# A change to a kernel

A Trainium2 kernel in Tile. Each change is traced through the code before it is run; then its result is given, and at the end why.

## The inputs

From the reference program:

~~~python
kernel_name = 'mk_seq_preln_d1_jaxref_r4_c6da50'
_drawn_inputs = setup_inputs
def setup_inputs(seed: int=0):
    np.random.seed(seed)
    _w = jnp.asarray
    def _L0_attn_setup():
        import jax, jax.numpy as jnp
        import numpy as np
        B, T, D = (4, 1024, 256)
        HD = 64
        H = D // HD
        C = 64
        key = jax.random.key(seed)
        k1, k2, k3 = jax.random.split(key, 3)
        out = jax.random.normal(k1, (B, T, D), jnp.float32)
        W_write = jax.random.normal(k2, (D, D), jnp.float32) * 0.03
        W_read = jax.random.normal(k3, (D, D), jnp.float32) * 0.03
        decay = jnp.full((H,), 4.6, jnp.float32)
        log_alpha = jnp.log(jnp.full((H,), 0.03, jnp.float32))
        return {'out': out, 'W_write': W_write, 'W_read': W_read, 'decay': decay, 'log_alpha': log_alpha}
    _L0_attn_in = _L0_attn_setup()
    def _L0_ffn_setup():
        import jax, jax.numpy as jnp
        import numpy as np
        NUM_EXPERTS = 8
        TOP_K = 2
        key = jax.random.key(seed)
        ks = jax.random.split(key, 6)
        B, S, D, F = (2, 512, 256, 1024)
        E = NUM_EXPERTS
        sd = 1.0 / np.sqrt(D)
        sf = 1.0 / np.sqrt(F)
        return {'x': jax.random.normal(ks[0], (B, S, D), dtype=jnp.float32), 'gate_w': jax.random.normal(ks[1], (E, D), dtype=jnp.float32) * sd, 'w1': jax.random.uniform(ks[2], (F, E, D), dtype=jnp.float32, minval=-sd, maxval=sd), 'b1': jax.random.uniform(ks[3], (E, F), dtype=jnp.float32, minval=-sd, maxval=sd), 'w2': jax.random.uniform(ks[4], (D, E, F), dtype=jnp.float32, minval=-sf, maxval=sf), 'b2': jax.random.uniform(ks[5], (E, D), dtype=jnp.float32, minval=-sf, maxval=sf)}
    _L0_ffn_in = _L0_ffn_setup()
    _d = {'L0_attn_out': _L0_attn_in['out'], 'L0_attn_W_write': _L0_attn_in['W_write'], 'L0_attn_W_read': _L0_attn_in['W_read'], 'L0_attn_decay': _L0_attn_in['decay'], 'L0_attn_log_alpha': _L0_attn_in['log_alpha'], 'L0_ffn_gate_w': _L0_ffn_in['gate_w'], 'L0_ffn_w1': _L0_ffn_in['w1'], 'L0_ffn_b1': _L0_ffn_in['b1'], 'L0_ffn_w2': _L0_ffn_in['w2'], 'L0_ffn_b2': _L0_ffn_in['b2']}
    _x0 = _d['L0_attn_out']
    _d['L0_attn_out'] = jax.random.normal(jax.random.fold_in(jax.random.key(seed), 1), (2, 2048, 256), dtype=_x0.dtype)
    del _x0
    return _d
def setup_inputs(seed=0):
    import zlib
    import numpy as np
    out = dict(_drawn_inputs(seed))
    spreads = {'L0_attn_decay': (4.599999904632568, 0.2), 'L0_attn_log_alpha': (-3.5065579414367676, 0.2)}
    factors = {'L0_ffn_b1': 8.0, 'L0_ffn_b2': 8.0}
    for name, (base, spread) in spreads.items():
        noise = np.random.default_rng([zlib.crc32(name.encode()), seed]).standard_normal(out[name].shape)
        drawn = base * np.exp(spread * noise) if base else spread * noise
        out[name] = jnp.asarray(drawn.astype(out[name].dtype))
    for name, factor in factors.items():
        out[name] = (out[name] * factor).astype(out[name].dtype)
    return out
~~~

## The kernel

This version passes the check below.

~~~python
from contextlib import ExitStack
import concourse.bass as bass
import concourse.tile as tile
from concourse import mybir
from concourse.ap import dram_disjoint_views
from concourse.bass import IndirectOffsetOnAxis, ds
from concourse.masks import make_identity
from concourse._compat import with_exitstack
F32 = mybir.dt.float32
I32 = mybir.dt.int32
AF = mybir.ActivationFunctionType
ALU = mybir.AluOpType
AX = mybir.AxisListType
PSUM = bass.MemoryType.PSUM
ENG = mybir.EngineType
P = 128
B, T, D = 2, 2048, 256
H, HD = 4, 64
E, F = 8, 1024
N = B * T
NC = T // P
G = 4
NG = N // (G * P)
FC = F // P
SB = 128
RB = N + SB
ROW = D + E + 1
DUMMY = E * RB
EPS = 1e-5
def full_by(q):
    return max(0, -(-(2 * G * P * (q + 1) - E * (SB - 1)) // SB))
EARLY = [0] + [full_by(q) - (full_by(q - 1) if q > 1 else 0) for q in range(1, NG - 1)]
NMAX = (2 * N + E * (SB - 1)) // SB - sum(EARLY)
NTILE = sum(EARLY) + NMAX
@with_exitstack
def block_kernel(
    ctx: ExitStack,
    tc: tile.TileContext,
    x: bass.AP,
    wwT: bass.AP,
    wrT: bass.AP,
    wr: bass.AP,
    decay: bass.AP,
    log_alpha: bass.AP,
    gateT: bass.AP,
    w1: bass.AP,
    b1: bass.AP,
    w2: bass.AP,
    b2: bass.AP,
    out: bass.AP,
    slots: bass.AP,
):
    nc = tc.nc
    keep = ctx.enter_context(tc.tile_pool(name="keep", bufs=1))
    grp = ctx.enter_context(tc.tile_pool(name="grp", bufs=2))
    chk = ctx.enter_context(tc.tile_pool(name="chk", bufs=2))
    sml = ctx.enter_context(tc.tile_pool(name="sml", bufs=2))
    tok = ctx.enter_context(tc.tile_pool(name="tok", bufs=3))
    ps_t = ctx.enter_context(tc.tile_pool(name="ps_t", bufs=1, space=PSUM))
    ps_m = ctx.enter_context(tc.tile_pool(name="ps_m", bufs=3, space=PSUM))
    ps_s = ctx.enter_context(tc.tile_pool(name="ps_s", bufs=1, space=PSUM))
    ps_y = ctx.enter_context(tc.tile_pool(name="ps_y", bufs=2, space=PSUM))
    def one(shape, dt, name):
        return keep.tile(shape, dt, name=name)
    w2_sb = one([P, E, FC * D], F32, "w2_sb")
    b1_sb = one([P, E, FC], F32, "b1_sb")
    def load_x(p):
        xin = chk.tile([P, B, D], F32, tag="xin", name=f"xin_{p}", bufs=3)
        nc.sync.dma_start(xin, x.rearrange("b t d -> t b d")[p * P : (p + 1) * P])
        return xin
    ctx.enter_context(tc.manual_schedule(engines={ENG.PE, ENG.DVE, ENG.Activation, ENG.Pool, ENG.SP}))
    wwg = one([P, 2, D + E], F32, "wwg")
    wrg = one([P, 2, D + E], F32, "wrg")
    dec = one([P, 6], F32, "dec")
    lal = one([P, 2], F32, "lal")
    wr_sb = one([P, 2, D], F32, "wr_sb")
    xins = {0: load_x(0)}
    nc.scalar.dma_start(dec, decay)
    nc.scalar.dma_start(lal, log_alpha)
    nc.sync.dma_start(wwg[:, :, :D], wwT.rearrange("(c p) o -> p c o", p=P))
    nc.scalar.dma_start(wwg[:, :, D:], gateT.rearrange("(c p) e -> p c e", p=P))
    xins[1] = load_x(1)
    nc.scalar.dma_start(wrg[:, :, :D], wrT.rearrange("(c p) o -> p c o", p=P))
    nc.scalar.dma_start(wr_sb, wr.rearrange("(c p) o -> p c o", p=P))
    def iota(t, pattern, base, step):
        nc.gpsimd.iota(t, pattern, base=base, channel_multiplier=step, allow_small_or_imprecise_dtypes=True)
        return t
    ident = one([P, P], F32, "ident")
    make_identity(nc, ident)
    expo = one([P, G], F32, "expo")
    nc.gpsimd.memset(expo, -0.5)
    age = iota(one([P, P], F32, "age"), [[1, P]], -1, -1)
    pos = iota(one([P, P], F32, "pos"), [[1, P]], 0, 0)
    left = iota(one([P, 1], F32, "left"), [[0, 1]], P - 1, -1)
    neg = one([P, 6], F32, "neg")
    nc.vector.tensor_scalar(neg, dec, -1.0, None, ALU.mult)
    mag = one([P, 6], F32, "mag")
    nc.vector.tensor_tensor(mag, dec, neg, ALU.max)
    lg = one([P, 6], F32, "lg")
    nc.scalar.activation(lg, mag, AF.Exp, scale=-1.0)
    alpha = one([P, 2], F32, "alpha")
    nc.scalar.activation(alpha, lal, AF.Exp)
    nc.vector.tensor_scalar(neg, neg, 0.0, None, ALU.max)
    nc.vector.tensor_scalar(age, age, 0.0, None, ALU.max)
    def decays():
        nc.vector.tensor_scalar(lg, lg, 1.0, None, ALU.add)
        nc.scalar.activation(lg, lg, AF.Ln)
        yield
        nc.vector.tensor_tensor(lg, lg, neg, ALU.add)
        nc.vector.tensor_scalar(lg, lg, -1.0, None, ALU.mult)
        nc.vector.tensor_scalar(g_w, lg[:, 0:H], left, None, ALU.mult)
        for h in range(H):
            nc.scalar.activation(dmask[:, h % 2, h // 2, :], age, AF.Exp, scale=lg[:, h : h + 1])
        dmask4 = dmask.rearrange("p j g c -> p (j g) c")
        nc.gpsimd.affine_select(
            out=dmask4, in_=dmask4, pattern=[[0, H], [1, P]], compare_op=ALU.is_gt,
            fill=0.0, base=0, channel_multiplier=-1,
        )
        nc.scalar.activation(g_w, g_w, AF.Exp)
        nc.scalar.activation(g_c, lg[:, 4:6], AF.Exp, scale=float(P))
        for hh in range(2):
            nc.scalar.activation(g_p[:, hh, :], pos, AF.Exp, scale=lg[:, 4 + hh : 5 + hh])
        yield
    dmask = one([P, 2, 2, P], F32, "dmask")
    g_p = one([P, 2, P], F32, "g_p")
    g_w = one([P, H], F32, "g_w")
    g_c = one([P, 2], F32, "g_c")
    ones = one([P, P], F32, "ones")
    before = one([P, P], F32, "before")
    state = one([P, B, 2, HD], F32, "state")
    pcol = one([P, 1], F32, "pcol")
    empty = one([P, ROW], F32, "empty")
    ebase, e_of, rank_e = one([P, E], F32, "ebase"), one([P, E], F32, "e_of"), one([P, E], F32, "rank_e")
    carry, taken = one([P, E], F32, "carry"), one([P, E], F32, "taken")
    jj = one([P, NMAX], F32, "jj")
    token = one([P, NC, B], F32, "token")
    not_over = one([P, E, E], F32, "not_over")
    base_e = one([P, G, E], F32, "base_e")
    def setup_rest():
        nc.gpsimd.memset(ones, 1.0)
        nc.gpsimd.memset(state, 0.0)
        iota(pcol, [[0, 1]], 0, 1)
        nc.gpsimd.memset(empty, 0.0)
        nc.gpsimd.tensor_scalar(empty[:, ROW - 1 : ROW], pcol, float(N), None, ALU.add)
        nc.scalar.dma_start(slots[DUMMY : DUMMY + SB, :], empty)
        nc.scalar.dma_start(out[N : N + SB, :], empty[:, :D])
        nc.gpsimd.memset(before, 1.0)
        nc.gpsimd.affine_select(
            out=before, in_=before, pattern=[[1, P]], compare_op=ALU.is_gt,
            fill=0.0, base=0, channel_multiplier=-1,
        )
        iota(ebase, [[RB, E]], 0, 0)
        iota(e_of, [[1, E]], 0, 0)
        iota(rank_e, [[-1, E]], E, 0)
        nc.gpsimd.tensor_copy(carry, ebase)
        nc.gpsimd.tensor_copy(taken, ebase)
        iota(jj, [[1, NMAX]], 0, 0)
        iota(token, [[P, NC], [T, B]], 0, 1)
        nc.gpsimd.memset(not_over, 1.0)
        nc.gpsimd.affine_select(
            out=not_over, in_=not_over, pattern=[[1, E], [-1, E]], compare_op=ALU.is_ge,
            fill=0.0, base=0, channel_multiplier=0,
        )
        nc.gpsimd.memset(base_e, 2.718281828459045)
        nc.scalar.dma_start(b1_sb, b1)
    slot_views = iter(dram_disjoint_views(slots, 2 * N // P + E + NTILE))
    out_views = iter(dram_disjoint_views(out, NC + NTILE))
    def behind(ins, names):
        for name in names:
            tc.add_manual_dep(
                ins.ins, name, mybir.DependencyInfo(mybir.DependencyClass.Sync, mybir.DependencyReason.DATA),
                reason="rows in DRAM",
            )
    def up_to(q, writes):
        mine = [name for group, name in writes if group <= q]
        writes[:] = [w for w in writes if w[0] > q]
        return mine
    def wide(t, k):
        return t.unsqueeze(2).to_broadcast([P, t.shape[1], k])
    def by_e(t, n):
        return t.unsqueeze(1).to_broadcast([P, n, t.shape[1]])
    def rstd_of(var, n, name):
        ve = sml.tile([P, n], F32, tag=f"ve{n}", name=f"ve_{name}")
        nc.vector.tensor_scalar(ve, var, EPS, None, ALU.add)
        r = sml.tile([P, n], F32, tag=f"rstd{n}", name=f"rstd_{name}")
        nc.gpsimd.tensor_tensor(r, ve, expo[:, :n], ALU.pow)
        return ve, r
    def shift_of(mean, r, n, name):
        nm = sml.tile([P, n], F32, tag=f"shift{n}", name=f"shift_{name}")
        nc.vector.scalar_tensor_tensor(nm, mean, -1.0, r, ALU.mult, ALU.mult)
        return nm
    gsum = one([P, E], F32, "gsum")
    ys, wks, yTs, x1s, ups, stats2, rgs, wkgs = {}, {}, {}, {}, {}, {}, {}, {}
    shifts, decayed, vs, rdTs, means = {}, {}, {}, {}, {}
    EASY = 8
    BUSY = 8
    LATE = 6
    mark = {}
    landing = []
    def group_tiles(q):
        if q not in x1s:
            x1s[q] = grp.tile([P, G, D + E], F32, tag="x1", name=f"x1_{q}")
            stats2[q] = grp.tile([P, G, 2], F32, tag="mv2", name=f"mv2_{q}")
            means[q] = grp.tile([P, G], F32, tag="mean1", name=f"mean1_{q}")
        return x1s[q], stats2[q]
    def norm_stats(p):
        xin = xins[p]
        st = sml.tile([P, B, 6], F32, tag="st", name=f"st_{p}")
        mv = sml.tile([P, B, 2], F32, tag="mv", name=f"mv_{p}", bufs=3)
        for b in range(B):
            nc.vector.bn_stats(st[:, b, :], xin[:, b, :])
            nc.vector.bn_aggr(mv[:, b, :], st[:, b, :])
        ups[p] = (mv, *rstd_of(mv[:, :, 1], B, f"a{p}"))
    def norm(p):
        xin = xins[p]
        mv, ve, rstd = ups[p]
        shift = shift_of(mv[:, :, 0], rstd, B, f"a{p}")
        ups[p] = (mv, ve, rstd, shift)
        up = sml.tile([P, B], F32, tag="up", name=f"up_{p}")
        nc.vector.tensor_scalar(up, rstd, 1.0, None, ALU.add)
        shifts[p] = (shift, up)
        if p < EASY:
            normed(p)
    def normed(p):
        xin, (mv, ve, rstd, shift) = xins[p], ups[p]
        ups[p] = (mv, ve, rstd)
        y = chk.tile([P, B, D], F32, tag="y", name=f"y_{p}", bufs=3)
        for b in range(B):
            if 0 < p < EASY:
                nc.scalar.activation(
                    y[:, b, :], xin[:, b, :], AF.Identity, bias=shift[:, b : b + 1], scale=rstd[:, b : b + 1]
                )
            else:
                nc.vector.tensor_scalar(
                    y[:, b, :], xin[:, b, :], rstd[:, b : b + 1], shift[:, b : b + 1], ALU.mult, ALU.add
                )
        wk = chk.tile([P, B, D], F32, tag="wk", name=f"wk_{p}")
        if p == 0:
            nc.gpsimd.memset(wk[0:1, :, :], 0.0)
        else:
            nc.sync.dma_start(wk[0:1, :, :], ys[p - 1][127:128, :, :])
        nc.sync.dma_start(wk[1:113, :, :], y[0:112, :, :])
        nc.sync.dma_start(wk[113:128, :, :], y[112:127, :, :])
        ys[p], wks[p] = y, wk
        if p + 2 < NC:
            xins[p + 2] = load_x(p + 2)
    def sums(p):
        q, at = p // 2, 2 * (p % 2)
        xin, (shift, up) = xins.pop(p), shifts.pop(p)
        x1, _ = group_tiles(q)
        for b in range(B):
            nc.scalar.activation(
                x1[:, at + b, :D], xin[:, b, :], AF.Identity, bias=shift[:, b : b + 1], scale=up[:, b : b + 1]
            )
    def gate_parts(p):
        mv, ve, rstd = ups[p]
        at = 2 * (p % 2)
        nc.gpsimd.tensor_copy(means[p // 2][:, at : at + B], mv[:, :, 0])
        std1 = sml.tile([P, B], F32, tag="std1", name=f"std1_{p}", bufs=3)
        nc.vector.tensor_tensor(std1, ve, rstd, ALU.mult)
        nc.vector.tensor_scalar(std1, std1, 1.0, None, ALU.add)
        ups[p] = std1
    def transposes(p):
        yT = chk.tile([P, B, 2, P + 1], F32, tag="yT", name=f"yT_{p}")
        pt = ps_t.tile([P, B, 2, P], F32, tag="pt", name=f"pt_{p}")
        for b in range(B):
            for c in range(2):
                nc.tensor.transpose(pt[:, b, c, :], ys[p][:, b, c * P : (c + 1) * P], ident)
        if p == 0:
            nc.gpsimd.memset(yT[:, :, :, 0:1], 0.0)
            nc.vector.tensor_copy(yT[:, :, :, 1:], pt)
        else:
            nc.scalar.copy(yT[:, :, :, 0:1], yTs[p - 1][:, :, :, P : P + 1])
            nc.scalar.copy(yT[:, :, :, 1:], pt)
        yTs[p] = yT
    def scaled_reads(p):
        if p:
            rg = chk.tile([P, B, 2, P], F32, tag="rg", name=f"rg_{p}", bufs=1)
            nc.vector.tensor_tensor(
                rg, yTs[p][:, :, :, 1:], g_p.unsqueeze(1).to_broadcast([P, B, 2, P]), ALU.mult
            )
            rgs[p] = rg
    def scaled_writes(p):
        if p < NC - 1:
            wkg = chk.tile([P, B, H, HD], F32, tag="wkg", name=f"wkg_{p}", bufs=1)
            wk = wks[p].rearrange("p b (h d) -> p b h d", h=H)
            if p < EASY:
                for h in range(H):
                    nc.scalar.activation(wkg[:, :, h], wk[:, :, h], AF.Identity, scale=g_w[:, h : h + 1])
            else:
                for b in range(B):
                    nc.vector.tensor_tensor(
                        wkg[:, b], wk[:, b], g_w.unsqueeze(2).to_broadcast([P, H, HD]), ALU.mult
                    )
            wkgs[p] = wkg
    def second_stats(p):
        q, at = p // 2, 2 * (p % 2)
        x1, mv2 = group_tiles(q)
        st2 = sml.tile([P, B, 6], F32, tag="st2", name=f"st2_{p}")
        for b in range(B):
            nc.vector.bn_stats(st2[:, b, :], x1[:, at + b, :D])
            nc.vector.bn_aggr(mv2[:, at + b, :], st2[:, b, :])
    def decay_state(p):
        decayed[p] = chk.tile([P, B, 2, HD], F32, tag="decayed", name="decayed", bufs=1)
        if p < EASY:
            for hh in range(2):
                nc.scalar.activation(decayed[p][:, :, hh], state[:, :, hh], AF.Identity, scale=g_c[:, hh : hh + 1])
            return
        nc.gpsimd.tensor_tensor(
            decayed[p], state, g_c.unsqueeze(1).unsqueeze(3).to_broadcast([P, B, 2, HD]), ALU.mult
        )
    def result(p):
        q, at = p // 2, 2 * (p % 2)
        x1, _ = group_tiles(q)
        for b in range(B):
            pool, tag = (ps_y, "py") if p + 1 < BUSY else (ps_m, "pm")
            pO = pool.tile([P, D + E], F32, tag=tag, name=f"pO_{p}_{b}")
            for c in range(2):
                nc.tensor.matmul(
                    pO, lhsT=rdTs[p][:, c, b * P : (b + 1) * P], rhs=wrg[:, c, :], start=(c == 0), stop=(c == 1)
                )
            nc.vector.tensor_tensor(x1[:, at + b, :], x1[:, at + b, :], pO, ALU.add)
            if b == B - 1:
                rows = next(out_views)[:N].rearrange("(b t) d -> t b d", b=B)
                row_write = nc.sync.dma_start(rows[p * P : (p + 1) * P], x1[:, at : at + B, :D])
                landing.append((q, row_write.ins.name))
                second_stats(p)
            yield
    def attention(p):
        q, at = p // 2, 2 * (p % 2)
        first, last = p == 0, p == NC - 1
        x1, _ = group_tiles(q)
        yT = yTs[p]
        if not last:
            norm(p + 1)
        for b in range(B):
            pv = ps_m.tile([P, D + E], F32, tag="pm", name=f"pv_{p}_{b}")
            for c in range(2):
                nc.tensor.matmul(pv, lhsT=yT[:, b, c, 1:], rhs=wwg[:, c, :], start=(c == 0), stop=(c == 1))
            v = chk.tile([P, D + E], F32, tag="v", name=f"v_{p}_{b}")
            mark[0] = nc.scalar.copy(v, pv).ins.name
            vs[b] = v
        pS = ps_s.tile([P, 2, 512], F32, tag="pS", name=f"pS_{p}")
        for b in range(B):
            for hh in range(2):
                for j in range(2):
                    r = slice(j * HD, (j + 1) * HD)
                    nc.tensor.matmul(
                        pS[:, j, (2 * b + hh) * P : (2 * b + hh + 1) * P],
                        lhsT=yT[r, b, hh, 0:P], rhs=yT[r, b, hh, 1:], start=True, stop=True,
                    )
        A = chk.tile([P, 2, B, 2 * P], F32, tag="A", name=f"A_{p}", bufs=1)
        nc.vector.tensor_tensor(
            A, pS.rearrange("p j (b g) -> p j b g", b=B),
            dmask.rearrange("p j g c -> p j (g c)").unsqueeze(2).to_broadcast([P, 2, B, 2 * P]), ALU.mult,
        )
        if not last and p + 1 >= EASY:
            normed(p + 1)
        if not last:
            decay_state(p)
        yield
        scaled_writes(p)
        if first:
            gate_products()
            yield
            yield
        else:
            yield from result(p - 1)
        if not last:
            transposes(p + 1)
            sums(p + 1)
        gate_parts(p)
        std1 = ups.pop(p)
        for b in range(B):
            nc.vector.tensor_scalar(x1[:, at + b, D:], vs[b][:, D:], std1[:, b : b + 1], None, ALU.mult)
        yield
        pR = ps_s.tile([P, 2, 512], F32, tag="pS", name=f"pR_{p}")
        for b in range(B):
            to = slice(b * P, (b + 1) * P)
            if not first:
                for hh in range(2):
                    for j in range(2):
                        r = slice(j * HD, (j + 1) * HD)
                        nc.tensor.matmul(
                            pR[r, hh, to], lhsT=state[r, b, hh, :], rhs=rgs[p][r, b, hh, :], start=True, stop=False,
                        )
            for hh in range(2):
                for j in range(2):
                    hs = slice((2 * hh + j) * HD, (2 * hh + j + 1) * HD)
                    nc.tensor.matmul(
                        pR[j * HD : (j + 1) * HD, hh, to], lhsT=vs[b][:, hs], rhs=A[:, j, b, hh * P : (hh + 1) * P],
                        start=first, stop=True,
                    )
        rdT = chk.tile([P, 2, B * P], F32, tag="rdT", name=f"rdT_{p}", bufs=1)
        mark[0] = nc.scalar.copy(rdT, pR[:, :, : B * P]).ins.name
        rdTs[p] = rdT
        if not last:
            pW = ps_m.tile([P, B, 2, HD], F32, tag="pm", name=f"pW_{p}")
            for b in range(B):
                for hh in range(2):
                    for j in range(2):
                        h = 2 * hh + j
                        nc.tensor.matmul(
                            pW[j * HD : (j + 1) * HD, b, hh, :], lhsT=wkgs[p][:, b, h, :],
                            rhs=vs[b][:, h * HD : (h + 1) * HD], start=True, stop=True,
                        )
            scaled_reads(p + 1)
            nc.vector.tensor_tensor(state, decayed.pop(p), pW, ALU.add)
        yield
        if p + 2 < NC:
            norm_stats(p + 2)
        yield
        yield
    turn = [0]
    filled = []
    def to_slots(q, index, rows):
        put = nc.gpsimd.indirect_dma_start(
            out=next(slot_views), out_offset=IndirectOffsetOnAxis(ap=index, axis=0), in_=rows, in_offset=None,
        )
        behind(put, [mark[0]])
        filled.append((q, put.ins.name))
    def route(q):
        early = 2 * q + 2 < BUSY
        easy = nc.gpsimd if early else nc.vector
        x1, mv2 = x1s[q], stats2[q]
        _, rstd2 = rstd_of(mv2[:, :, 1], G, f"b{q}")
        yield
        yield
        yield
        pay = grp.tile([P, G, ROW], F32, tag="pay", name=f"pay_{q}")
        def mat(name):
            return sml.tile([P, G, E], F32, tag=name, name=f"{name}_{q}")
        def col(name):
            return sml.tile([P, G], F32, tag=name, name=f"{name}_{q}")
        pL, pr, mx = mat("pL"), mat("pr"), col("mx")
        off = col("off")
        nc.vector.tensor_tensor(off, means[q], mv2[:, :, 0], ALU.subtract)
        nc.vector.tensor_tensor(pL, wide(off, E), by_e(gsum, G), ALU.mult)
        nc.vector.tensor_tensor(pL, x1[:, :, D:], pL, ALU.add)
        nc.vector.tensor_tensor(pL, pL, wide(rstd2, E), ALU.mult)
        shift2 = shift_of(mv2[:, :, 0], rstd2, G, f"b{q}")
        def payload(i):
            nc.scalar.activation(
                pay[:, i, 0:D], x1[:, i, :D], AF.Identity, bias=shift2[:, i : i + 1], scale=rstd2[:, i : i + 1]
            )
        nc.vector.tensor_reduce(mx, pL, AX.X, ALU.max)
        payload(0)
        yield
        eq, oh0, oh1, ohs, sm = mat("eq"), mat("oh0"), mat("oh1"), mat("ohs"), col("sm")
        def pick(src, oh):
            nc.vector.tensor_tensor(eq, src, wide(mx, E), ALU.is_equal)
            nc.vector.tensor_tensor(eq, eq, by_e(rank_e, G), ALU.mult)
            nc.vector.tensor_reduce(sm, eq, AX.X, ALU.max)
            nc.vector.tensor_tensor(oh, by_e(rank_e, G), wide(sm, E), ALU.is_equal)
        nc.vector.tensor_tensor(pr, pL, wide(mx, E), ALU.subtract)
        payload(1)
        pick(pL, oh0)
        yield
        if early:
            nc.scalar.activation(pr, pr, AF.Exp)
        else:
            nc.gpsimd.tensor_tensor(pr[:, : G // 2], base_e[:, : G // 2], pr[:, : G // 2], ALU.pow)
        payload(2)
        nc.vector.scalar_tensor_tensor(ohs, oh0, -1e30, pL, ALU.mult, ALU.add)
        nc.vector.tensor_reduce(mx, ohs, AX.X, ALU.max)
        pick(ohs, oh1)
        nc.vector.tensor_tensor(ohs, oh0, oh1, ALU.add)
        yield
        payload(3)
        nc.vector.tensor_copy(
            pay[:, :, ROW - 1 : ROW], token[:, 2 * q : 2 * q + 2, :].rearrange("p c b -> p (c b)").unsqueeze(2)
        )
        if not early:
            nc.gpsimd.tensor_tensor(pr[:, G // 2 :], base_e[:, G // 2 :], pr[:, G // 2 :], ALU.pow)
        yield
        for _ in range(2):
            yield
        pK = ps_m.tile([P, 2, G * E], F32, tag="pm", name=f"pK_{q}")
        nc.tensor.matmul(pK[:, 0, :], lhsT=before, rhs=ohs.rearrange("p g e -> p (g e)"), start=True, stop=True)
        nc.tensor.matmul(pK[:, 1, :], lhsT=ones, rhs=ohs.rearrange("p g e -> p (g e)"), start=True, stop=True)
        cnt = sml.tile([P, 2, G * E], F32, tag="cnt", name=f"cnt_{q}")
        nc.vector.tensor_reduce(sm, pr, AX.X, ALU.add)
        nc.vector.reciprocal(sm, sm)
        nc.vector.tensor_tensor(pr, pr, wide(sm, E), ALU.mult)
        nc.vector.tensor_tensor(pay[:, :, D : D + E], pr, ohs, ALU.mult)
        nc.vector.tensor_copy(cnt, pK)
        yield
        while turn[0] < q:
            yield
        for i in range(G):
            es = slice(i * E, (i + 1) * E)
            easy.tensor_tensor(cnt[:, 0, es], cnt[:, 0, es], carry, ALU.add)
            easy.tensor_tensor(carry, carry, cnt[:, 1, es], ALU.add)
        yield
        at = cnt[:, 0, :].rearrange("p (g e) -> p g e", e=E)
        slot_i = sml.tile([P, 2, G], I32, tag="slot_i", name=f"slot_i_{q}")
        for k, oh in enumerate((oh0, oh1)):
            nc.vector.tensor_tensor(oh, oh, at, ALU.mult)
            slot = sml.tile([P, G], F32, tag=f"slot{k}", name=f"slot_{q}_{k}")
            nc.vector.tensor_reduce(slot, oh, AX.X, ALU.add)
            nc.vector.tensor_copy(slot_i[:, k, :], slot)
            if k == 0:
                yield
        numbers = dispatch(q) if q < NG - 1 else dispatch_rest()
        for k in range(2):
            for i in range(G):
                to_slots(q, slot_i[:, k, i : i + 1], pay[:, i, :])
                yield
                next(numbers, None)
        yield from numbers
        turn[0] = q + 1
        tiles.extend(found)
        found.clear()
    tiles, found = [], []
    def whole(n_f, n, name):
        upto = sml.tile([P, E], F32, tag="upto", name=f"upto_{name}")
        sofar = sml.tile([P, E, E], F32, tag="sofar", name=f"sofar_{name}")
        nc.vector.tensor_tensor(sofar, by_e(n_f, E), not_over, ALU.mult)
        nc.vector.tensor_reduce(upto, sofar, AX.X, ALU.add)
        yield
        origin = sml.tile([P, E], F32, tag="origin", name=f"origin_{name}")
        nc.vector.tensor_tensor(origin, upto, n_f, ALU.subtract)
        nc.vector.scalar_tensor_tensor(origin, origin, -float(SB), taken, ALU.mult, ALU.add)
        tmp = sml.tile([P, n, E], F32, tag=f"tmp{n}", name=f"tmp_{name}", bufs=1)
        pick = sml.tile([P, n, E], F32, tag=f"pick{n}", name=f"pick_{name}", bufs=1)
        nc.vector.tensor_tensor(tmp, wide(jj[:, :n], E), by_e(upto, n), ALU.is_ge)
        ef = sml.tile([P, n], F32, tag=f"ef{n}", name=f"ef_{name}", bufs=1)
        nc.vector.tensor_reduce(ef, tmp, AX.X, ALU.add)
        nc.vector.tensor_tensor(pick, wide(ef, E), by_e(e_of, n), ALU.is_equal)
        yield
        nc.vector.tensor_tensor(tmp, pick, by_e(origin, n), ALU.mult)
        row = sml.tile([P, n], F32, tag=f"row{n}", name=f"row_{name}", bufs=1)
        nc.vector.tensor_reduce(row, tmp, AX.X, ALU.add)
        nc.vector.scalar_tensor_tensor(row, jj[:, :n], float(SB), row, ALU.mult, ALU.add)
        return ef, row, pick
    def dispatch(q):
        n = EARLY[q]
        if not n:
            return
        n_i = sml.tile([P, E], I32, tag="n_i", name=f"n_i_{q}")
        n_f = sml.tile([P, E], F32, tag="n_f", name=f"n_f_{q}")
        nc.vector.tensor_tensor(n_i, carry, taken, ALU.subtract)
        nc.vector.tensor_scalar(n_i, n_i, SB.bit_length() - 1, None, ALU.logical_shift_right)
        nc.vector.tensor_copy(n_f, n_i)
        yield
        ef, row, pick = yield from whole(n_f, n, str(q))
        t_e = one([P, n], I32, f"t_e_{q}")
        t_row = one([P, n], I32, f"t_row_{q}")
        hot = one([P, n, E], F32, f"hot_{q}")
        nc.vector.tensor_copy(t_row, row)
        nc.vector.tensor_copy(t_e, ef)
        yield
        nc.vector.tensor_copy(hot, pick)
        got = sml.tile([P, E], F32, tag="got", name=f"got_{q}")
        nc.vector.tensor_reduce(got, pick.rearrange("p n e -> p e n"), AX.X, ALU.add)
        nc.vector.scalar_tensor_tensor(taken, got, float(SB), taken, ALU.mult, ALU.add)
        found.extend((t_e[0:1, j : j + 1], t_row[0:1, j : j + 1], hot[:, j, :], q) for j in range(n))
    def dispatch_rest():
        gap_i = one([P, E], I32, "gap_i")
        nc.vector.tensor_copy(gap_i, carry)
        n_i, n_f = one([P, E], I32, "n_i"), one([P, E], F32, "n_f")
        nc.vector.tensor_tensor(n_i, carry, taken, ALU.subtract)
        nc.vector.tensor_scalar(n_i, n_i, SB - 1, None, ALU.add)
        nc.vector.tensor_scalar(n_i, n_i, SB.bit_length() - 1, None, ALU.logical_shift_right)
        nc.vector.tensor_copy(n_f, n_i)
        for e in range(E):
            at = load(gap_i[0:1, e : e + 1], ENG.SP, DUMMY - SB)
            filled.append((NG - 1, nc.sync.dma_start(next(slot_views)[ds(at, SB), :], empty).ins.name))
        yield
        ef, row, _ = yield from whole(n_f, NMAX, "rest")
        yield
        act = one([P, NMAX], F32, "act")
        nc.vector.tensor_scalar(act, ef, float(E), None, ALU.is_lt)
        nc.vector.scalar_tensor_tensor(row, row, -float(DUMMY), act, ALU.add, ALU.mult)
        nc.vector.tensor_scalar(ef, ef, float(E - 1), None, ALU.min)
        tile_e, tile_row = one([P, NMAX], I32, "tile_e"), one([P, NMAX], I32, "tile_row")
        nc.vector.tensor_scalar(tile_row, row, float(DUMMY), None, ALU.add)
        nc.vector.tensor_copy(tile_e, ef)
        yield
        hot = one([P, NMAX, E], F32, "hot")
        nc.vector.tensor_tensor(hot, wide(ef, E), by_e(e_of, NMAX), ALU.is_equal)
        found.extend(
            (tile_e[0:1, j : j + 1], tile_row[0:1, j : j + 1], hot[:, j, :], NG - 1) for j in range(NMAX)
        )
    got, ready = {}, {}
    stream = {"asked": 0, "piece": 0}
    due = []
    added = []
    def load(src, engine, most):
        _, (value,) = nc.values_load_multi_w_load_instructions(
            src, [engine], min_val=0, max_val=most, bass_reorder=False
        )
        return value
    def ask(t):
        e_at, row_at, _, q = tiles[t]
        r0, ev = load(row_at, ENG.SP, DUMMY), load(e_at, ENG.SP, E - 1)
        b2c = tok.tile([P, D], F32, tag="b2c", name=f"b2c_{t}", bufs=4)
        nc.sync.dma_start(b2c, b2[ds(ev, 1), :].to_broadcast([P, D]))
        w1c = tok.tile([P, 2, F], F32, tag="w1c", name=f"w1c_{t}", bufs=4)
        nc.sync.dma_start(
            w1c.rearrange("p c f -> p (c f)"), w1.rearrange("e p n -> (e p) n")[ds(ev * P, P), :]
        )
        xg = tok.tile([P, ROW], F32, tag="xg", name=f"xg_{t}", bufs=4)
        behind(nc.sync.dma_start(xg, next(slot_views)[ds(r0, SB), :]), up_to(q, filled))
        got[t] = (xg, b2c, w1c)
    def ask_on(upto):
        while stream["asked"] < min(upto, len(tiles)):
            ask(stream["asked"])
            stream["asked"] += 1
    def prepare(t):
        e_at, _, hot, _ = tiles[t]
        xg, b2c, w1c = got.pop(t)
        px = ps_t.tile([P, 2, SB], F32, tag="pt", name=f"px_{t}")
        for c in range(2):
            nc.tensor.transpose(px[:, c, :], xg[:, c * P : (c + 1) * P], ident)
        xT = tok.tile([P, 2, SB], F32, tag="xT", name=f"xT_{t}", bufs=2)
        nc.vector.tensor_copy(xT, px)
        yield
        ev = load(e_at, ENG.DVE, E - 1)
        b1c = tok.tile([P, FC], F32, tag="b1c", name=f"b1c_{t}")
        nc.vector.tensor_copy(b1c.unsqueeze(1), b1_sb[:, ds(ev, 1), :])
        at = load(e_at, ENG.PE, E - 1)
        yield
        cw = tok.tile([P, E], F32, tag="cw", name=f"cw_{t}", bufs=2)
        nc.vector.tensor_tensor(cw, xg[:, D : D + E], hot, ALU.mult)
        wt = tok.tile([P, 1], F32, tag="wt", name=f"wt_{t}")
        nc.vector.tensor_reduce(wt, cw, AX.X, ALU.add)
        dest = tok.tile([P, 1], I32, tag="dest", name=f"dest_{t}", bufs=6)
        nc.vector.tensor_copy(dest, xg[:, ROW - 1 : ROW])
        ready[t] = dict(xT=xT, b1c=b1c, w1c=w1c, at=at, wt=wt, dest=dest, b2c=b2c)
    LAG = 3
    coming = []
    def second(t, fc, hT):
        r = ready[t]
        if fc == 0:
            r["py"] = ps_y.tile([P, D + E], F32, tag="py", name=f"py_{t}")[:, :D]
        nc.tensor.matmul(
            r["py"], lhsT=hT, rhs=w2_sb[:, ds(r["at"], 1), fc * D : (fc + 1) * D].rearrange("p a d -> p (a d)"),
            start=(fc == 0), stop=(fc == FC - 1),
        )
        if fc == FC - 1:
            yo = tok.tile([P, D], F32, tag="yo", name=f"yo_{t}")
            nc.vector.tensor_tensor(yo, r["py"], r["b2c"], ALU.add)
            nc.vector.tensor_scalar(yo, yo, r["wt"], None, ALU.mult)
            add = nc.gpsimd.indirect_dma_start(
                out=next(out_views), out_offset=IndirectOffsetOnAxis(ap=r["dest"], axis=0),
                in_=yo, in_offset=None, compute_op=ALU.add,
            )
            behind(add, up_to(tiles[t][3], landing) + added)
            added[:] = [add.ins.name]
            del ready[t]
    def piece():
        t, fc = divmod(stream["piece"], FC)
        if t >= len(tiles):
            return False
        if t not in ready:
            ask_on(t + 1)
            if not coming:
                coming.append(prepare(t))
            for _ in coming.pop():
                pass
        if fc == 1:
            ask_on(t + 4)
        if fc >= 3 and t + 1 < len(tiles) and t + 1 not in ready:
            ask_on(t + 2)
            if not coming:
                coming.append(prepare(t + 1))
            if next(coming[0], True):
                coming.pop()
        r = ready[t]
        ph = ps_m.tile([P, SB], F32, tag="pm", name=f"ph_{t}_{fc}")
        for c in range(2):
            nc.tensor.matmul(
                ph, lhsT=r["w1c"][:, c, fc * P : (fc + 1) * P], rhs=r["xT"][:, c, :],
                start=(c == 0), stop=(c == 1),
            )
        hT = tok.tile([P, SB], F32, tag="hT", name=f"hT_{t}_{fc}", bufs=6)
        mark[0] = nc.scalar.activation(hT, ph, AF.Gelu_apprx_tanh, bias=r["b1c"][:, fc : fc + 1]).ins.name
        due.append((t, fc, hT))
        while len(due) > LAG:
            second(*due.pop(0))
        stream["piece"] += 1
        return True
    start = decays()
    norm_stats(0)
    next(start)
    norm(0)
    transposes(0)
    norm_stats(1)
    next(start)
    sums(0)
    setup_rest()
    for c in range(2):
        nc.vector.tensor_scalar(wrg[:, c, :D], wrg[:, c, :D], alpha[:, c : c + 1], None, ALU.mult)
    STEPS = 7
    routing = []
    def advance():
        routing[:] = [r for r in routing if next(r, routing) is not routing]
    def pieces_by(p, k):
        n = 0.0
        for q, count in enumerate(EARLY):
            share = (p * STEPS + k + 1 - (2 * q + LATE) * STEPS) / (2 * STEPS)
            n += count * FC * min(max(share, 0), 1)
        return int(n)
    def gate_products():
        pg = ps_m.tile([P, 3, E], F32, tag="pm", name="pg")
        for m in range(2):
            for c in range(2):
                nc.tensor.matmul(
                    pg[:, m, :], lhsT=wr_sb[:, c, m * P : (m + 1) * P], rhs=wwg[:, c, D:], start=(c == 0), stop=(c == 1)
                )
        for c in range(2):
            nc.tensor.matmul(pg[:, 2, :], lhsT=ones, rhs=wwg[:, c, D:], start=(c == 0), stop=(c == 1))
        for m in range(2):
            nc.vector.tensor_scalar(wrg[:, m, D:], pg[:, m, :], alpha[:, m : m + 1], None, ALU.mult)
        nc.vector.tensor_copy(gsum, pg[:, 2, :])
    for p in range(NC):
        if p < E // 2:
            es = slice(2 * p, 2 * p + 2)
            nc.scalar.dma_start(w2_sb[:, es, :], w2.rearrange("e p n -> p e n")[:, es, :])
        for k, _ in enumerate(attention(p)):
            if p % 2 == 0 and p and k == 2:
                routing.insert(0, route(p // 2 - 1))
            todo = pieces_by(p, k) - stream["piece"]
            if p < BUSY:
                advance()
            for i in range(todo):
                piece()
                if p >= BUSY and (i % 2 == 0 or i == todo - 1):
                    advance()
        if p % 2 and p >= BUSY:
            while routing:
                advance()
        ask_on(stream["piece"] // FC + 2)
    for _ in result(NC - 1):
        piece()
    routing.append(route(NG - 1))
    while piece():
        advance()
        if not routing:
            ask_on(stream["piece"] // FC + 4)
    while routing:
        advance()
    while piece():
        pass
    while due:
        second(*due.pop(0))
def kernel(
    L0_attn_out, L0_attn_W_write, L0_attn_W_read, L0_attn_decay, L0_attn_log_alpha,
    L0_ffn_gate_w, L0_ffn_w1, L0_ffn_b1, L0_ffn_w2, L0_ffn_b2,
):
    import numpy as np
    import concourse.bacc as bacc
    from concourse.bass_utils import run_bass_kernel_spmd
    def by_pair(a):
        return np.repeat(np.asarray(a).reshape(2, 2).T, HD, axis=0)
    decay = np.asarray(L0_attn_decay)
    w1 = np.asarray(L0_ffn_w1).transpose(1, 2, 0).reshape(E, 2, P, F).transpose(0, 2, 1, 3)
    w2 = np.asarray(L0_ffn_w2).transpose(1, 2, 0).reshape(E, FC, P, D).transpose(0, 2, 1, 3)
    ins = {
        "x": L0_attn_out,
        "wwT": np.asarray(L0_attn_W_write).T,
        "wrT": np.asarray(L0_attn_W_read).T,
        "wr": L0_attn_W_read,
        "decay": np.concatenate([np.broadcast_to(decay, (P, H)), by_pair(decay)], axis=1),
        "log_alpha": by_pair(L0_attn_log_alpha),
        "gateT": np.asarray(L0_ffn_gate_w).T,
        "w1": w1.reshape(E, P, 2 * F),
        "b1": np.asarray(L0_ffn_b1).reshape(E, FC, P).transpose(2, 0, 1),
        "w2": w2.reshape(E, P, FC * D),
        "b2": L0_ffn_b2,
    }
    nc = bacc.Bacc("TRN2", target_bir_lowering=False, num_devices=1)
    arrays, args = {}, []
    for name, a in ins.items():
        a = np.ascontiguousarray(a)
        arrays[f"in_{name}"] = a
        args.append(nc.dram_tensor(f"in_{name}", a.shape, mybir.dt.from_np(a.dtype), kind="ExternalInput").ap())
    out = nc.dram_tensor("out_0", (N + SB, D), F32, kind="ExternalOutput").ap()
    slots = nc.dram_tensor("slots", (DUMMY + SB, ROW), F32, kind="Internal").ap()
    with tile.TileContext(nc) as tc:
        block_kernel(tc, *args, out, slots)
    r = run_bass_kernel_spmd(nc, [arrays], core_ids=[0])
    return r.results[0]["out_0"][:N].reshape(B, T, D)
~~~

## The check

Each version is built for the chip and then run in the instruction-level simulator with its race detector on. The run must end, and the outputs must be finite and agree with the reference within bounds. A version can fail by a data race, a semaphore race, a deadlock, NaN or inf, wrong values, a read of memory that it has not written, or a refusal by the build. The simulator fills memory that was never written with NaN and refuses most reads of bytes that still belong to an earlier tile. Tile gives a tile its slot at its first write; tiles of one tag take their slots in the order in which the code first writes them, while other ready work may be reordered; a deadlock over slots is found when the kernel is built. The race detector takes semaphore waits and drains, with what follows from them, as order. Queue order serves between TensorE's matmuls and transposes, except in the row-tile case below; on another engine it does not order a compute instruction's write after an earlier compute instruction's read, whatever the distance. It also counts as data races, when nothing orders them, two engines on one PSUM bank and 32-partition quadrant, reads included; two matmuls from different row tiles of one tiling mode into one bank and quadrant; and two Pool instructions in which different Q7 cores both read or both write the same 16 partitions, the cores being counted from each operand's start partition. A wait on an engine's compute instruction covers its earlier compute instructions. Most reads of SBUF or PSUM bytes last written under another tensor's name are refused, padding included.

## Change 1, to the kernel above

~~~diff
--- before.py
+++ after.py
@@ -276,7 +276,7 @@
     def scaled_reads(p):
         if p:
             rg = chk.tile([P, B, 2, P], F32, tag="rg", name=f"rg_{p}", bufs=1)
-            nc.vector.tensor_tensor(
+            (nc.gpsimd if p < EASY else nc.vector).tensor_tensor(
                 rg, yTs[p][:, :, :, 1:], g_p.unsqueeze(1).to_broadcast([P, B, 2, P]), ALU.mult
             )
             rgs[p] = rg
@@ -356,6 +356,8 @@
         )
         if not last and p + 1 >= EASY:
             normed(p + 1)
+        if p + 2 < NC:
+            norm_stats(p + 2)
         if not last:
             decay_state(p)
         yield
@@ -407,8 +409,6 @@
             scaled_reads(p + 1)
             nc.vector.tensor_tensor(state, decayed.pop(p), pW, ALU.add)
         yield
-        if p + 2 < NC:
-            norm_stats(p + 2)
         yield
         yield
     turn = [0]
~~~

### Trace

1. Hunks in order.
   - Hunk 1: `scaled_reads(p)` issues the product into `rg` (tag "rg", bufs=1, [128,2,2,128] fp32) on gpsimd for 1 <= p < 8, and on vector from p = 8.
   - Hunk 2: `norm_stats(p + 2)` is added to `attention(p)`, after `norm(p + 1)`, the `A` product and `normed(p + 1)`, before `decay_state(p)` and the first `yield`.
   - Hunk 3: the same call leaves the end of `attention(p)`. It touches tags "st", "mv" (bufs=3), "ve2" and "rstd2" (bufs=2 from `sml`).

2. Hunk 1: is the operation legal on Pool? `rg`, `yTs[p]` and `g_p` are tiles of `chk` and `keep`, all SBUF. The Trainium skill's PSUM page bars GpSimd from PSUM only, and none is touched. All three operands start at partition 0 and span 128, so each Q7 core works on its own 16 partitions. The operand form, with `unsqueeze(1).to_broadcast`, resembles the Pool product in `decay_state`. Legal.

3. Hunk 1: are the bytes written and ordered? `yT` for p+1 is written by `transposes(p + 1)`, earlier in `attention(p)`, on ACT. `g_p` comes from `decays()`. The slot of `rg_{p}` is released by the `pR` matmuls of `attention(p)`, which are issued before `scaled_reads(p + 1)`. Tile sets these cross-engine waits from the tile accesses, so the Pool write follows the last PE read of the old `rg`. Nothing is met here.

4. Hunk 2: does `xins[p + 2]` exist at the new place? `normed(p)` runs `xins[p + 2] = load_x(p + 2)`. For p = 0, `norm(0)` calls it before the loop; for p = 8, `attention(7)` calls `normed(8)`; for p = 13, `attention(12)` calls `normed(13)`, which loads 15. Every key is present. The slot of `xin_{p+3}`, which `normed(p + 1)` loads, is that of `xin_p`, whose last reader `sums(p)` was issued in `attention(p-1)` or the prologue.

5. Tag "mv", bufs=3. At the new place `mv_p` is still to be read by `gate_parts(p)`, `mv_{p+1}` is live, and `mv_{p+2}` takes the third slot, that of `mv_{p-1}`, whose last read was `gate_parts(p-1)`. It fits. Tag "st" is consumed inside `norm_stats` itself, so two slots do.

6. Tags "ve2" and "rstd2": do two slots suffice? `rstd_of(var, n, name)` makes `ve` with `tag=f"ve{n}"` and `r` with `tag=f"rstd{n}"`, with no bufs, so `sml`'s 2 apply. `route` uses n = G = 4, other tags. With B = 2, the writers of "ve2" are only `ve_a0`, `ve_a1`, `ve_a2` and so on.

7. Last readers of `ve_ap`. `ups[p]` keeps `(mv, ve, rstd)` through `norm` and `normed`, and `gate_parts(p)` reads both: `nc.vector.tensor_tensor(std1, ve, rstd, ALU.mult)`. `gate_parts(p)` runs in `attention(p)` after the third yield, following `transposes(p + 1)` and `sums(p + 1)`.

8. By hand, p = 0. The prologue writes `ve_a0` (slot 0) and `ve_a1` (slot 1). In `attention(0)`, `norm(1)` comes first, then `norm_stats(2)` issues `nc.vector.tensor_scalar(ve, var, EPS, ...)` into `ve_a2`. That needs slot 0, released only after every accessor of `ve_a0`. The `std1` product of `gate_parts(0)` is one, and it is written later, on the same DVE queue. Before the change, `norm_stats(2)` stood after `gate_parts(0)`, so the slot was free.

9. Could the later instruction overtake? `tc.manual_schedule(engines={ENG.PE, ENG.DVE, ENG.Activation, ENG.Pool, ENG.SP})` names DVE, read here as keeping that engine's instructions as written. So the write of `ve_a2` waits on an instruction behind itself: a cycle. Were reordering allowed, the `std1` product, needing only `ve_a0` and `rstd_a0`, could run first; its body is not printed.

10. "rstd2" repeats it: `rstd_a2` on Pool needs the slot of `rstd_a0`, read by the same DVE product. The pattern recurs at p = 7 (`ve_a9` against `ve_a7`) and p = 13 (`ve_a15` against `ve_a13`).

11. Weighing: the moved statistics need three live `ve` and `rstd` tiles where two slots exist, already in the first chunk. The Pool move shows no fault. The forecast is a deadlock over slots, found when the kernel is built, with the remaining doubt on how strictly the manual schedule holds DVE to written order.

Verdict before the run: it deadlocks (chance of passing: 4 in 100).

### Result

The version deadlocked.

~~~text
DeadlockException: Deadlock detected!
Tile ve_a2_266 (needed by I-267, InstTensorScalarPtr from kernel.py::184) is waiting for a slot of tag 've2' of pool 'sml' (bufs=2); all of that tag's slots are held by ve_a0_149, ve_a1_182.
Tile pv_1_1_346 (needed by I-347, InstMatmult from kernel.py::339) is waiting for a slot of tag 'pm' of pool 'ps_m' (bufs=3); all of that tag's slots are held by pW_0_315, pg_278, pv_1_0_341.
If the tiles on a line above must be live at the same time, raise bufs= for their tag or give some of them another tag.
  line 781, in kernel: with tile.TileContext(nc) as tc:
~~~

## Trying a fix

Steps 6 to 9 found it: `ve_a2_266` waits for tag 've2' (bufs=2) held by `ve_a0_149` and `ve_a1_182`. The 'pm' line follows, `pg_278` likely awaiting DVE reads behind that write. Step 10 names 'rstd2'. Both tags need a third slot, at their allocation in `rstd_of`, keeping the early statistics.

~~~diff
--- before.py
+++ after.py
@@ -181,7 +181,7 @@
         return t.unsqueeze(1).to_broadcast([P, n, t.shape[1]])
     def rstd_of(var, n, name):
-        ve = sml.tile([P, n], F32, tag=f"ve{n}", name=f"ve_{name}")
+        ve = sml.tile([P, n], F32, tag=f"ve{n}", name=f"ve_{name}", bufs=3)
         nc.vector.tensor_scalar(ve, var, EPS, None, ALU.add)
-        r = sml.tile([P, n], F32, tag=f"rstd{n}", name=f"rstd_{name}")
+        r = sml.tile([P, n], F32, tag=f"rstd{n}", name=f"rstd_{name}", bufs=3)
         nc.gpsimd.tensor_tensor(r, ve, expo[:, :n], ALU.pow)
         return ve, r
~~~

With three slots, `ve_a{p+2}` and `rstd_a{p+2}` take those of chunk p-1, last read by `gate_parts(p - 1)` in the previous `attention`. "mv" already has three; "shift2" and "up2" are written in `norm`, which did not move. The `route` tags gain a slot too, for at most a few hundred bytes per partition in all. The remaining risk is a fault of the Pool product `rg` that the deadlock hid; its operands are in SBUF tiles and start at partition 0, so it looks small. Chance of passing: 90 in 100.

The patched version passed the check.

The run confirms the patch as a whole; the patched version was not run on a chip. The patch cures the fault and gives up nothing of the change, only a little SBUF. The message with steps 7 and 8 bears out the third slot for 've2'. "Both tags need a third slot" is not shown for 'rstd2': that hunk was not tested alone, and in `attention(0)` two slots would merely make Pool wait for a DVE product. The tag that the try calls "up2" is "up" in the code; it is written in `norm`, as the try says. The printed code shows no other place that has to be mended.

## Why change 1 failed

A tile's first write takes a slot only when every accessor of the slot's earlier tile is ordered. An engine kept in written order therefore cannot issue that write ahead of the earlier tile's last read on the same engine. This rule comes from the code and the message. Before the change the statistics for chunk p + 2 were written after `gate_parts(p)`, so two slots were enough.

On a chip. The build stops while the instructions are being ordered, so no program exists and nothing reaches a chip.

The trace in hindsight. Steps 7 and 8 decided it, and both hold.

Step 10 claims too much: it says that "rstd2" repeats the cycle, but `rstd_a2` is written on Pool and the slot of `rstd_a0` is freed by a product on DVE. That write does not stand ahead of the product in one queue. In `attention(0)` no DVE instruction between the moved call and the product reads `rstd_a2`, so by itself the tag would only make Pool wait there.

Step 9 rested on a reading of `manual_schedule`, whose body is not printed; the deadlock agrees with that reading. The tag "rstd2" is not in the message, and no run shown raises "ve2" alone. The Pool product of step 2 stays in the patched version, so its legality and ordering are settled for the check.

To carry over. When a call that allocates tiles moves earlier in a loop whose engine order is kept as written, count for each tag, including those allocated in helpers such as `rstd_of`, the earlier tiles whose last reader now comes after the new first write. If they fill all of `bufs`, the write must wait. That wait is a deadlock where the reader that would free the slot itself stands behind the write, in the same engine's queue or through what it depends on; otherwise it only delays the write.
